# A change to a kernel

A Trainium2 kernel in raw Bass. Each change is traced through the code before it is run; then its result is given, and at the end why.

## The inputs

From the reference program:

~~~python
kernel_name = 'mk_xattn_seq_d4_seqx_r8_5ddb6a'
~~~

The reference program's inputs, by name, type and shape:

~~~text
x: float32 [16, 128, 256]
ctx_2048: float32 [16, 128, 256]
mask_BxS2_ik0: int32 [16, 128]
mask_1x1xSxS2_fc1: float32 [1, 1, 128, 128]
mask_Bx1xSxS2_ff1: float32 [16, 1, 128, 128]
L0_xattn_Wq: float32 [128, 128]
L0_xattn_Wk: float32 [128, 128]
L0_xattn_Wv: float32 [128, 128]
L0_xattn_Wo: float32 [128, 128]
L0_xattn_ln_q_g: float32 [128]
L0_xattn_ln_q_b: float32 [128]
L0_xattn_ln_kv_g: float32 [128]
L0_xattn_ln_kv_b: float32 [128]
L0_xattn_ffn_ln_g: float32 [128]
L0_xattn_ffn_ln_b: float32 [128]
L0_xattn_W1: float32 [128, 256]
L0_xattn_b1: float32 [256]
L0_xattn_W2: float32 [256, 128]
L0_xattn_b2: float32 [128]
L1_xattn_q_w: float32 [256, 256]
L1_xattn_q_b: float32 [256]
L1_xattn_kv_w: float32 [256, 512]
L1_xattn_kv_b: float32 [512]
L1_xattn_out_w: float32 [256, 256]
L1_xattn_out_b: float32 [256]
L1_xattn_postnorm_w: float32 [256]
L1_xattn_mlp_w1: float32 [256, 1024]
L1_xattn_mlp_b1: float32 [1024]
L1_xattn_mlp_w2: float32 [1024, 256]
L1_xattn_mlp_b2: float32 [256]
L2_xattn_ln1_scale: float32 [256]
L2_xattn_ln1_offset: float32 [256]
L2_xattn_wq1: float32 [256, 2048]
L2_xattn_bq1: float32 [2048]
L2_xattn_wk1: float32 [256, 2048]
L2_xattn_bk1: float32 [2048]
L2_xattn_wv1: float32 [256, 2048]
L2_xattn_bv1: float32 [2048]
L2_xattn_wo1: float32 [2048, 256]
L2_xattn_bo1: float32 [256]
L2_xattn_bias_k1: float32 [1, 1, 16, 128]
L2_xattn_bias_v1: float32 [1, 1, 16, 128]
L2_xattn_ln2_scale: float32 [256]
L2_xattn_ln2_offset: float32 [256]
L2_xattn_wq2: float32 [256, 2048]
L2_xattn_bq2: float32 [2048]
L2_xattn_wk2: float32 [256, 2048]
L2_xattn_bk2: float32 [2048]
L2_xattn_wv2: float32 [256, 2048]
L2_xattn_bv2: float32 [2048]
L2_xattn_wo2: float32 [2048, 256]
L2_xattn_bo2: float32 [256]
L2_xattn_bias_k2: float32 [1, 1, 16, 128]
L2_xattn_bias_v2: float32 [1, 1, 16, 128]
L2_xattn_ln_mlp_scale: float32 [256]
L2_xattn_ln_mlp_offset: float32 [256]
L2_xattn_w_fc1: float32 [256, 1024]
L2_xattn_b_fc1: float32 [1024]
L2_xattn_w_fc2: float32 [1024, 256]
L2_xattn_b_fc2: float32 [256]
L3_xattn_ln1_s: float32 [256]
L3_xattn_ln1_b: float32 [256]
L3_xattn_w_qkv: float32 [256, 768]
L3_xattn_b_qkv: float32 [768]
L3_xattn_w_ao: float32 [256, 256]
L3_xattn_b_ao: float32 [256]
L3_xattn_ln2_s: float32 [256]
L3_xattn_ln2_b: float32 [256]
L3_xattn_w_q: float32 [256, 256]
L3_xattn_b_q: float32 [256]
L3_xattn_w_kv: float32 [256, 512]
L3_xattn_b_kv: float32 [512]
L3_xattn_w_co: float32 [256, 256]
L3_xattn_b_co: float32 [256]
L3_xattn_ln3_s: float32 [256]
L3_xattn_ln3_b: float32 [256]
L3_xattn_w1: float32 [256, 1024]
L3_xattn_b1: float32 [1024]
L3_xattn_w2: float32 [1024, 256]
L3_xattn_b2: float32 [256]
~~~

## The kernel

This version passes the check below. Parts that the changes do not touch are left out, as marked.

~~~python
from contextlib import ExitStack
import numpy as np
import concourse.bass as bass
from concourse import mybir
F32 = mybir.dt.float32
BF16 = mybir.dt.bfloat16
I32 = mybir.dt.int32
ALU = mybir.AluOpType
ACT = mybir.ActivationFunctionType
AX = mybir.AxisListType.X
P = 128
B = 16
D = 256
S = 128
H = 16
BANK = 512
# ... lines 17 to 31 left out
COL_AT = {}
# ... lines 33 to 36 left out
ROW_LEN = {n: (S if n.startswith("l0") else D) for n in ROWS}
ROW_AT = {n: sum(ROW_LEN[m] for m in ROWS[:i]) for i, n in enumerate(ROWS)}
N_ROWS = sum(ROW_LEN.values())
class Bank:
    def __init__(self, ap, full, free, jobs):
        self.ap, self.full, self.free, self.jobs = ap, full, free, jobs
    def nth(self, step, job):
        return step * self.jobs + job + 1
class Step:
# ... lines 46 to 48 left out
    def times(self, count, more):
        return self.n * count + more
# ... lines 51 to 73 left out
def load_constants(c, l1_loaded):
    nc = c.nc
    loaded, made, shapes_loaded = (c.lasting(n) for n in ("constants_loaded", "constants_made", "shapes_loaded"))
    with nc.Block() as block:
        @block.sync
        def _(sync):
            sync.dma_start(c.shapes[:, :], c.dram["shapes"]).then_inc(shapes_loaded, 16)
            sync.dma_start(c.cols[:, :], c.dram["cols"]).then_inc(loaded, 16)
            sync.dma_start(c.rows[:, :], c.dram["rows"].rearrange("(a n) -> a n", a=1).to_broadcast([P, N_ROWS]))\
                .then_inc(loaded, 16)
            mine = [n for n in WEIGHTS_01 if n.startswith("l0")]
# ... lines 85 to 92 left out
        def _(pool):
# ... lines 94 to 106 left out
            pool.tensor_copy(c.select[:, :], c.shapes[:, 2 * H:]).then_inc(made, 1)
            pool.wait_ge(made, 11)
def inverse_root(pool, c, chain, at, value, out, eps, n):
    small = c.epsilons[:, 0 if eps == 1e-5 else 1:1 if eps == 1e-5 else 2].unsqueeze(1).to_broadcast([P, n, 1])
    pool.tensor_tensor(out=out, in0=value, in1=small, op=ALU.add).then_inc(chain, 1)
    pool.wait_ge(chain, at + 1)
    return pool.tensor_tensor(out=out, in0=out, in1=c.minus_half[:, 0:n].unsqueeze(2), op=ALU.pow)
def carry_wait(act, c):
    c.carried = (c.carried + 1) % 8
    act.activation(c.waiter_act[:, c.carried:c.carried + 1], c.minus_half[:, 0:1], ACT.Copy)
def norm_transposed(c, name, gamma, beta, add=False):
    nc = c.nc
    with ExitStack() as ctx:
        def sb(n, shape, dt=F32):
            return ctx.enter_context(nc.sbuf_tensor(f"{name}_{n}", shape, dt))
# ... lines 122 to 190 left out
        def _(act):
            def one(i, p, b):
                if add:
                    act.wait_ge(added[p].free, i + 1)
                    carry_wait(act, c)
                    act.activation(staged[:, p, :, :], c.acc[:, :, b, :], ACT.Copy).then_inc(acc_staged, 1)
                act.wait_ge(turned[p].full, i + 1)
                carry_wait(act, c)
                for t in range(2):
                    last = act.activation(c.nT[:, t, b, :], turned[p].ap[:, t * S:(t + 1) * S], ACT.Identity,
                                          bias=c.col(beta, t), scale=c.col(gamma, t))
                last.then_inc(turned[p].free, 1)
            steps(act, one)
def mlp(c, name, w1, b1, w2, func, width, hidden, finish):
# ... lines 205 to 209 left out
    with ExitStack() as ctx:
        def sb(n, shape, dt=F32):
            return ctx.enter_context(nc.sbuf_tensor(f"{name}_{n}", shape, dt))
# ... lines 213 to 276 left out
        def _(act):
            with act.Fori(0, groups // 2) as i:
                for p in range(2):
                    g = i * 2 + p
                    for f in range(ft):
                        bank = up[f % ups]
                        act.wait_ge(bank.full, bank.nth(g, f // ups))
                        act.activation(hT[:, p, f, :], bank.ap[:, :], func, bias=c.col(b1, f), scale=1.0)\
                            .then_inc(bank.free, 1)
        @block.vector
        def _(dve):
            with dve.Fori(0, groups // 2) as i:
                for p in range(2):
                    g = i * 2 + p
                    if channels:
                        bank = down[p]
                        dve.wait_ge(bank.full, i + 1)
                        dve.scalar_tensor_tensor(out=c.x_flat[:, bass.ds(g * BANK, BANK)], in0=bank.ap[:, :],
                                                 scalar=c.col("l0_b2", 0), in1=c.acc_flat[:, bass.ds(g * BANK, BANK)],
# ... lines 296 to 299 left out
                            b = g * 4 + n
                            dve.wait_ge(bias_added, b + 1)
                            dve.wait_ge(bank.full, g + 1)
                            dve.tensor_tensor(out=c.x[:, b, :], in0=c.x[:, b, :], in1=bank.ap[:, 0:D], op=ALU.add)\
                                .then_inc(bank.free, 1)
class Narrow:
    def __init__(self, name, channel_tiles, queries, keys, head_dim, scale, lag, early_jobs, back_jobs, schedule):
        self.name = name
        self.ct = channel_tiles
        self.nq, self.nk, self.dh = queries, keys, head_dim
        self.scale = scale
        self.qt, self.kt = queries // P, keys // P
        self.heads_a_tile = H // channel_tiles
        self.hq, self.hk = BANK // queries, BANK // keys
        self.score_jobs = self.qt * H // self.hk
        self.turned_jobs = self.kt * H // self.hq
        self.lag = lag
# ... lines 317 to 337 stand in the diff
    masked = z.name.startswith("l3")
    cross = z is LAYER3_CROSS
    with ExitStack() as ctx:
        def sb(n, shape, dt=F32):
            return ctx.enter_context(nc.sbuf_tensor(f"{z.name}_{n}", shape, dt))
        sems = []
        def sem(n):
            sems.append(ctx.enter_context(nc.semaphore(f"{z.name}_{n}")))
            return sems[-1]
        QK = sb("QK", [P, 2, z.ct * (z.nq + z.nk)])
        QT = [QK[:, p, 0:z.ct * z.nq].rearrange("p (t q) -> p t q", t=z.ct) for p in range(2)]
        KT = [QK[:, p, z.ct * z.nq:].rearrange("p (t k) -> p t k", t=z.ct) for p in range(2)]
        q_blocks = sb("q_blocks", [P, 2, H, z.nq])
        V = sb("V", [P, 2, z.kt, H, SLOT])
        neg_max_T = sb("neg_max_T", [P, 2, z.nq], BF16)
        width = z.ct * P
        q_bf = sb("q_bf", [P, z.ct, z.nq], BF16)
        k_blocks = sb("k_blocks", [P, H, z.nk], BF16)
        neg_max = sb("neg_max", [P, z.qt, H])
        neg_max_bf = sb("neg_max_bf", [P, z.qt, P], BF16)
        PT = sb("PT", [P, 3, BANK])
        ctx_den = sb("ctx_den", [P, 4, z.nq])
        rden = sb("rden", [P, z.qt, H, 1])
        ctx_q = sb("ctx_q", [P, z.qt, H, z.dh])
        ctx_T = sb("ctx_T", [P, z.ct, z.nq])
        x_T = sb("x_T", [P, 2, 4 * P])
        if l0:
# ... lines 365 to 367 left out
        if l1:
# ... lines 369 to 371 left out
            mask_row = sb("mask_row", [P, B, z.nk], BF16)
# ... lines 373 to 379 left out
        if l0 or l1:
            r = sb("r", [P, z.qt, width])
            rn = sb("rn", [P, z.qt, width])
            stats_b = sb("stats_b", [P, 2, 6])
            mean_var_b = sb("mean_var_b", [P, 2, 2])
            rstd_b = sb("rstd_b", [P, 2, 1])
        if l1 or cross:
            ctx_in = sb("ctx_in", [P, 2, 2, S])
        if masked:
            mask_in = sb("mask_in", [P, 2, 2, S])
            mask_mul = sb("mask_mul", [P, 2, 2, S])
            mask_add = sb("mask_add", [P, 2, 2, S])
            mask_left = sb("mask_left", [P, S])
            mask_parts = sb("mask_parts", [P, 2, 3, S], BF16)
            s_masked = sb("s_masked", [P, 2, BANK])
            s_biased = sb("s_biased", [P, 2, BANK])
            t_masked = sb("t_masked", [P, 3, BANK])
            t_shifted = sb("t_shifted", [P, 2, BANK])
        banks = [ctx.enter_context(nc.psum_tensor(f"{z.name}_psum{i}", [P, BANK], F32)) for i in range(8)]
# ... lines 399 to 405 stand in the diff
            context = group(6, "context", 1, 1)
            back = group(7, "back", 1, z.back_jobs)
        else:
            shifts = []
            context = [Bank(banks[4 + i], sem(f"context{i}_full"), sem(f"context{i}_free"), 1)
                       for i in range(2 if l0 else 1)]
            back = group(6, "back", 2, z.back_jobs)
        loaded = sem("loaded")
        set_up = sem("set_up")
        x_loaded = [sem(f"x_loaded{p}") for p in range(2)]
        mask_loaded = [sem(f"mask_loaded{p}") for p in range(2)]
        mask_made = sem("mask_made")
        mask_copied = sem("mask_copied")
        x_ready = sem("x_ready")
        stats_done = sem("stats_done")
        var_done = sem("var_done")
        rstd_done = sem("rstd_done")
# ... lines 423 to 425 left out
        ln_done = sem("ln_done")
        res_ready = sem("res_ready")
        blocks_ready = sem("blocks_ready")
        q_blocks_ready = sem("q_blocks_ready")
        s_ready = sem("s_ready")
        max_done = sem("max_done")
        probs_ready = sem("probs_ready")
        rden_done = sem("rden_done")
        stats_b_done = sem("stats_b_done")
        var_b_done = sem("var_b_done")
        rstd_b_part = sem("rstd_b_part")
        rstd_b_done = sem("rstd_b_done")
        rn_done = sem("rn_done")
        ctx.callback(clear_semaphores, nc, sems)
        block = ctx.enter_context(nc.Block())
        lag = z.lag
# ... lines 442 to 463 stand in the diff
        def all_heads(ap):
            return ap.unsqueeze(1).to_broadcast([P, 4, S])
        def out_evacuated(b):
            bk, k = K(OUT)
            return bk.free, bk.nth(b, k) + 1
        @block.sync
        def _(sync):
            for bk in front + turned + shifts + context + back:
                sync.sem_inc(bk.free, 1)
            if l1:
                sync.dma_start(mask_int[:, :], c.dram["mask_T"]).then_inc(loaded, 16)
                sync.dma_start(mask_row_int[:, :, :], c.dram["mask"].rearrange("(a b) s -> a b s", a=1))\
                    .then_inc(loaded, 16)
            if masked and not cross:
                sync.dma_start(mask_in[:, 0, :, :], c.dram["self_mask"].rearrange("w p s -> p w s"))\
                    .then_inc(loaded, 16)
            def load(b, p):
                if l0:
# ... lines 482 to 485 left out
                if l1 or cross:
# ... lines 487 to 491 left out
            if l0 or l1 or cross:
                for p in range(2):
                    load(p, p)
                with sync.Fori(1, B // 2) as i:
                    for p in range(2):
                        before = (i - 1) * 2 + p
                        if l0:
                            bk, k = F(T)
                            sync.wait_ge(bk.full, bk.nth(before, k))
                        else:
                            bk, k = F(V_JOBS[-1])
# ... lines 503 to 507 left out
        def _(pool):
# ... lines 509 to 512 left out
            if l1:
# ... lines 514 to 521 left out
            def make_masks(p, before):
                pool.tensor_tensor(out=mask_mul[:, p, :, :], in0=mask_in[:, p, :, :],
                                   in1=c.quarter[:, :].unsqueeze(2).to_broadcast([P, 2, S]), op=ALU.mult)\
# ... lines 525 to 527 left out
                left, one = mask_left[:, :], c.one[:, :].to_broadcast([P, S])
# ... lines 529 to 539 left out
            if masked and not cross:
                pool.wait_ge(loaded, 16)
                make_masks(0, 0)
            def begin(b, part):
                p = b.k % 2
                if part == 0 and l0:
# ... lines 546 to 548 left out
                if part == 0 and l1:
                    pool.tensor_copy(x_in[:, p, :], c.x[:, b.n, :]).then_inc(x_ready, 1)
                if part == 1 and not l1:
                    pool.wait_ge(var_done, b.n + 1)
                    n = 4 if l0 else 1
                    inverse_root(pool, c, rstd_part, b.n, mean_var[:, 0:n, 1:2], rstd[:, 0:n, :], 1e-5, n)\
                        .then_inc(rstd_done, 1)
                if part == 2 and l0:
# ... lines 557 to 562 left out
            def end(b, _, first):
                p = b.k % 2
                if l0:
                    return
                if not first:
                    bk, k = K(OUT)
                    pool.wait_ge(bk.free, b.times(bk.jobs, k + 2 - 2 * bk.jobs))
                    pool.tensor_tensor(out=c.waiter_pool[:, :], in0=c.one[:, :], in1=c.one[:, :], op=ALU.mult)
                pool.tensor_tensor(out=res[:, p, :], in0=c.x[:, b.n, :], in1=c.row(
                    "l1_out_b" if l1 else "l3_co_b" if cross else "l3_ao_b"), op=ALU.add).then_inc(res_ready, 1)
                if cross:
                    pool.wait_ge(mask_loaded[p], (b.n - p) * 8 + 16)
                    if not first:
                        bk = shifts[-1]
                        pool.wait_ge(bk.free, b.times(bk.jobs, 1 - bk.jobs))
                    make_masks(p, b.times(MASK_OPS, 0))
            def early(b, f):
                p = b.k % 2
# ... lines 581 to 597 stand in the diff
                    pool.wait_ge(bk.free, bk.nth(b.n, k) + 1)
                    p = b.k % 2 if cross else 0
                    pool.tensor_tensor(out=by_head(s_biased[:, j % 2, :]), in0=by_head(s_masked[:, j % 2, :]),
                                       in1=all_heads(mask_add[:, p, 0, :]), op=ALU.add).then_inc(s_ready, 1)
            def tail(b, m):
                if TAIL and m == OUT:
                    pool.wait_ge(var_b_done, b.n + 1)
                    n = z.qt
                    inverse_root(pool, c, rstd_b_part, b.n, mean_var_b[:, 0:n, 1:2], rstd_b[:, 0:n, :],
                                 1e-5 if l0 else 1e-6, n).then_inc(rstd_b_done, 1)
            stages = {"begin": begin, "early": early, "score": score, "tail": tail}
            def one_period(early_step, front_step, back_step):
                stages["end"] = lambda b, n: end(b, n, back_step is None)
                period(stages)(early_step, front_step, back_step)
            pipelined3(pool, B, 2, one_period)
        @block.tensor
        def _(pe):
            pe.wait_ge(set_up, 6 if l1 else 3)
            def early(b, f):
                p = b.k % 2
                bk, k = F(f)
                out = bk.ap
                if f == T:
                    if l1:
                        pe.wait_ge(x_ready, b.n + 1)
                    elif l0:
# ... lines 624 to 627 left out
                    for t in range(4 if l0 else 2):
                        src = x_in[:, p, t, :] if l0 else x_in[:, p, t * P:(t + 1) * P] if l1 else xn[:, t, :]
# ... lines 630 to 632 left out
                tk, t0 = F(T)
                pe.wait_ge(tk.free, tk.nth(b.n, t0) + 1)
                if l1 or cross:
# ... lines 636 to 640 left out
                if l0:
                    if f == K_JOB:
# ... lines 643 to 648 left out
                elif l1:
                    other = ctx_in[:, p, :, :]
                    if f == K_JOB:
                        for m in range(2):
                            for half, src in enumerate((other, own)):
# ... lines 654 to 657 left out
                    elif f == Q_JOB:
# ... lines 659 to 665 left out
                            last = pe.matmul(out[:, 0:D], src[:, t, :], w["l1_wv"][:, t, :],
                                             start=(t == 0), stop=(t == 1))
                else:
                    other = ctx_in[:, p, :, :] if cross else own
                    wq, wk, wv = (w["l3_wqc"], w["l3_wkc"], w["l3_wvc"]) if cross else (w["l3_wq"], w["l3_wk"], w["l3_wv"])
                    if f == K_JOB:
                        for j, (wt, src) in enumerate(((wq, own), (wk, other))):
                            for m in range(2):
                                for t in range(2):
                                    last = pe.matmul(out[:, (2 * j + m) * P:(2 * j + m + 1) * P],
                                                     wt[:, t, m * P:(m + 1) * P], src[:, t, :],
                                                     start=(t == 0), stop=(t == 1))
                    else:
                        for t in range(2):
                            last = pe.matmul(out[:, 0:D], other[:, t, :], wv[:, t, :], start=(t == 0), stop=(t == 1))
                last.then_inc(bk.full, 1)
            def score(b, j):
# ... lines 683 to 689 stand in the diff
                last = pe.matmul(bk.ap[:, :], q_bf[:, t, q * P:(q + 1) * P], k_blocks[:, h:h + z.hk, :],
                                 start=True, stop=not l1)
                if l1:
                    last = pe.matmul(bk.ap[:, :], c.ones_bf[:, :],
                                     mask_row[:, b.n, :].unsqueeze(1).to_broadcast([P, z.hk, z.nk]),
# ... lines 695 to 701 stand in the diff
                    last = pe.transpose(bk.ap[:, :].bitcast(BF16)[:, q * P:(q + 1) * P], neg_max_bf[:, q, :],
                                        c.ident_bf[:, :])
                last.then_inc(bk.full, 1)
# ... lines 705 to 711 stand in the diff
                        pe.wait_ge(bk.free, bk.nth(b.n, k) + 1)
                    pe.wait_ge(q_blocks_ready, b.times(z.ct, z.ct))
                    if masked:
                        pe.wait_ge(mask_made, b.times(MASK_OPS, MASK_OPS) if cross else MASK_OPS)
                if n < z.turned_jobs:
                    chunk, kt = n // z.kt, n % z.kt
                    h = chunk * z.hq
                    t = h // z.heads_a_tile
                    bk, k = turned[n % 2], n // 2
                    pe.wait_ge(bk.free, bk.nth(b.n, k))
                    last = pe.matmul(bk.ap[:, :], KT[p][:, t, kt * P:(kt + 1) * P], q_blocks[:, p, h:h + z.hq, :],
                                     start=True, stop=True)
                    if masked:
                        last.then_inc(bk.full, 1)
                        bk = shifts[n % 2]
                        pe.wait_ge(bk.free, bk.nth(b.n, k))
# ... lines 728 to 731 left out
                    for i in range(z.hq):
                        last = pe.matmul(bk.ap[:, i * z.nq:(i + 1) * z.nq],
                                         c.select16[:, h + i:h + i + 1].to_broadcast([P, P]), neg_max_T[:, p, :],
                                         start=False, stop=True, skip_group_check=True)
                    last.then_inc(bk.full, 1)
                if n >= lag:
                    m = n - lag
                    chunk, kt = m // z.kt, m % z.kt
                    pe.wait_ge(probs_ready, b.times(z.turned_jobs, m + 1))
                    for i in range(z.hq):
                        h = chunk * z.hq + i
                        g, j = h // 4, h % 4
                        cb, at = g * z.nq // BANK, g * z.nq % BANK
                        if kt == 0 and j == 0 and at == 0:
                            pe.wait_ge(context[cb].free, b.n + 1)
                        last = pe.matmul(context[cb].ap[j * SLOT:(j + 1) * SLOT, at:at + z.nq], V[:, p, kt, h, :],
                                         PT[:, m % 3, i * z.nq:(i + 1) * z.nq],
                                         start=(kt == 0), stop=(kt == z.kt - 1))
                    if kt == z.kt - 1 and (h + 1) * z.nq % (4 * BANK) == 0:
                        last.then_inc(context[cb].full, 1)
            def tail(b, m):
                bk, k = K(m)
# ... lines 754 to 762 left out
                elif m == CTX_T:
                    for j in TURN:
                        tb, tk = K(j)
# ... lines 766 to 768 left out
                    for i in range(2):
                        src = flat[:, i, :] if l0 else flat[:, 0, i * P:(i + 1) * P]
                        last = pe.transpose(out[:, i * P:(i + 1) * P], src, c.ident[:, :])
                elif m == OUT:
                    tb, tk = K(CTX_T)
                    pe.wait_ge(tb.free, tb.nth(b.n, tk) + 1)
                    pe.wait_ge(bk.free, bk.nth(b.n, k))
                    wo = c.w["l0_wo" if l0 else "l1_wo" if l1 else "l3_wco" if cross else "l3_wao"]
                    for q in range(z.qt):
                        for t in range(z.ct):
                            last = pe.matmul(out[:, q * width:(q + 1) * width], ctx_T[:, t, q * P:(q + 1) * P],
                                             wo[:, t, :], start=(t == 0), stop=(t == z.ct - 1 and not l0))
                        if l0:
                            last = pe.matmul(out[:, q * P:(q + 1) * P], x_T[:, b.k % 2, q * P:(q + 1) * P],
                                             c.ident[:, :], start=False, stop=True)
                else:
                    src = r
                    if m == TAIL[-1]:
                        pe.wait_ge(rn_done, b.n + 1)
                        src = rn
                    else:
                        ob, ok = K(OUT)
# ... lines 791 to 796 left out
            pipelined3(pe, B, 2, period({"early": early, "score": score, "turn": turn, "stream": stream, "tail": tail}))
        @block.scalar
        def _(act):
            act.wait_ge(set_up, 6 if l1 else 3)
            def early(b, f):
                p = b.k % 2
                bk, k = F(f)
                if f in V_JOBS:
                    return
                act.wait_ge(bk.full, bk.nth(b.n, k))
                if f == T:
                    if masked:
                        g, be = ("l3_ln2_g", "l3_ln2_b") if cross else ("l3_ln1_g", "l3_ln1_b")
                        for t in range(2):
                            last = act.activation(x_T[:, p, t * P:(t + 1) * P], bk.ap[:, t * P:(t + 1) * P], ACT.Identity,
                                                  bias=c.col(be, t), scale=c.col(g, t))
                    else:
# ... lines 814 to 830 stand in the diff
                if n >= z.turned_jobs:
                    return
                if l1 and n == 0:
                    act.activation(mask_step[:, :], mask_col[:, bass.ds(b.n, 1)], ACT.Copy).then_inc(mask_copied, 1)
                    act.wait_ge(mask_copied, b.n + 1)
                if masked:
                    act.wait_ge(shifts[n % 2].free, shifts[n % 2].nth(b.n, n // 2) + 1)
                    act.activation(PT[:, n % 3, :], t_shifted[:, n % 2, :], ACT.Exp).then_inc(probs_ready, 1)
                    return
                bk, k = turned[n % 2], n // 2
                act.wait_ge(bk.full, bk.nth(b.n, k))
                bias = mask_step[:, :] if l1 and n % z.kt == 0 else 0.0
                act.activation(PT[:, n % 3, :], bk.ap[:, :], ACT.Exp, bias=bias, scale=z.scale).then_inc(probs_ready, 1)
                act.wait_ge(probs_ready, b.times(z.turned_jobs, n + 1))
                act.sem_inc(bk.free, 1)
            def tail(b, m):
                bk, k = K(m)
                if m in TURN or m == OUT:
                    return
                act.wait_ge(bk.full, bk.nth(b.n, k))
                if m == CTX_T:
                    if l0:
                        last = act.activation(ctx_T[:, 0, :], bk.ap[:, 0:z.nq], ACT.Copy)
                    else:
                        name = "l1_v_b" if l1 else "l3_v_b2" if cross else "l3_v_b1"
                        for t in range(2):
                            last = act.activation(ctx_T[:, t, :], bk.ap[:, t * P:(t + 1) * P], ACT.Identity,
                                                  bias=c.col(name, t), scale=1.0)
                elif l0:
                    carry_wait(act, c)
                    if m == TAIL[-1]:
                        last = act.activation(c.nT_flat[:, bass.ds(b.n * 256, 256)], bk.ap[:, 0:256], ACT.Identity,
                                              bias=c.col("l0_ffn_b", 0), scale=c.col("l0_ffn_g", 0))
                    else:
                        last = act.activation(c.acc_flat[:, bass.ds(b.n * 256, 256)], bk.ap[:, 0:256], ACT.Copy)
                else:
                    carry_wait(act, c)
                    for t in range(2):
                        last = act.activation(c.nT[:, t, b.n, :], bk.ap[:, t * P:(t + 1) * P], ACT.Copy,
                                              scale=c.col("l1_post", t))
                last.then_inc(bk.free, 1)
            pipelined3(act, B, 2, period({"early": early, "stream": stream, "tail": tail}))
        @block.vector
        def _(dve):
            dve.wait_ge(set_up, 6 if l1 else 3)
            def begin(b, part):
                if l1:
                    return
                p = b.k % 2
                tiles = [x_in[:, p, t, :] for t in range(4)] if l0 else [c.x[:, b.n, :]]
                if part == 1:
                    if l0:
                        dve.wait_ge(x_ready, b.n + 1)
                    for t, x in enumerate(tiles):
# ... lines 885 to 891 left out
                if part == 2:
                    dve.wait_ge(rstd_done, b.n + 1)
                    for t, x in enumerate(tiles):
                        out = xn[:, t, :] if l0 else xn[:, 0:2, :].rearrange("p t c -> p (t c)")
# ... lines 896 to 898 left out
            def early(b, f):
# ... lines 900 to 902 left out
                bk, k = F(f)
                dve.wait_ge(bk.full, bk.nth(b.n, k))
                for t in range(2 if l0 else 1):
                    kt = t if l0 else f - V_JOBS[0]
                    src = bk.ap[:, t * width:(t + 1) * width].rearrange("p (h d) -> p h d", h=H)
                    last = dve.tensor_copy(V[:, p, kt, :, 0:z.dh], src)
                last.then_inc(bk.free, 1)
                if f == V_JOBS[0]:
                    bk, k = F(Q_JOB)
                    dve.wait_ge(bk.free, bk.nth(b.n, k) + 1)
                    for t in range(z.ct):
                        heads = slice(t * z.heads_a_tile, (t + 1) * z.heads_a_tile)
                        shape = [P, z.heads_a_tile, z.nq]
                        dve.tensor_tensor(out=q_blocks[:, p, heads, :],
                                          in0=QT[p][:, t, :].unsqueeze(1).to_broadcast(shape),
                                          in1=c.head_mask(z.dh)[:, heads].unsqueeze(2).to_broadcast(shape),
                                          op=ALU.mult).then_inc(q_blocks_ready, 1)
            def maximum(b, j, src):
                per_tile = H // z.hk
# ... lines 922 to 924 left out
            def score(b, j):
                bk, k = F(z.early_jobs + j)
                dve.wait_ge(bk.full, bk.nth(b.n, k))
                if not masked:
# ... lines 929 to 931 left out
                if cross:
                    dve.wait_ge(mask_made, b.times(MASK_OPS, MASK_OPS))
                dve.tensor_tensor(out=by_head(s_masked[:, j % 2, :]), in0=by_head(bk.ap[:, :]),
                                  in1=all_heads(mask_mul[:, p, 0, :]), op=ALU.mult).then_inc(bk.free, 1)
                if j > 0:
                    dve.wait_ge(s_ready, b.times(4, j))
                    maximum(b, j - 1, s_biased[:, (j - 1) % 2, :])
            def parts(b, _):
                if masked:
                    dve.wait_ge(s_ready, b.times(4, 4))
                    maximum(b, 3, s_biased[:, 1, :]).then_inc(max_done, 1)
                    dve.wait_ge(max_done, b.times(3, 1))
                else:
                    for j in (z.score_jobs - 2, z.score_jobs - 1):
                        bk, k = F(z.early_jobs + j)
                        dve.wait_ge(bk.free, bk.nth(b.n, k) + 1)
                    dve.sem_inc(max_done, 1)
                dve.tensor_copy(neg_max_bf[:, :, 0:H], neg_max[:, :, :]).then_inc(max_done, 1)
                dve.wait_ge(max_done, b.times(3, 2))
# ... lines 951 to 957 stand in the diff
                bk, k = shifts[n % 2], n // 2
                dve.wait_ge(bk.full, bk.nth(b.n, k))
                tb = turned[n % 2]
                dve.wait_ge(tb.free, tb.nth(b.n, k) + 1)
                if n >= 2:
                    dve.wait_ge(probs_ready, b.times(4, n - 1))
                dve.tensor_tensor(out=t_shifted[:, n % 2, :], in0=t_masked[:, n % 3, :], in1=bk.ap[:, :],
                                  op=ALU.add).then_inc(bk.free, 1)
            def stream(b, n):
                if masked:
                    if n < z.turned_jobs:
                        p = b.k % 2 if cross else 0
                        bk, k = turned[n % 2], n // 2
                        dve.wait_ge(bk.full, bk.nth(b.n, k))
                        dve.tensor_tensor(out=by_head(t_masked[:, n % 3, :]), in0=by_head(bk.ap[:, :]),
                                          in1=all_heads(mask_mul[:, p, 1, :]), op=ALU.mult).then_inc(bk.free, 1)
                    if 1 <= n <= z.turned_jobs:
                        shift(b, n - 1)
                for i, cb in enumerate(context):
                    if n == (z.turned_jobs * (i + 1)) // len(context) + lag - 1:
                        dve.wait_ge(cb.full, b.n + 1)
                        per = 4 // len(context)
                        dve.tensor_copy(ctx_den[:, i * per:(i + 1) * per, :].rearrange("p g q -> p (g q)"),
                                        cb.ap[:, 0:per * z.nq]).then_inc(cb.free, 1)
            def tail(b, m):
                p = b.k % 2
                bk, k = K(m)
                if m in TURN:
                    q = m - TURN[0]
                    dve.wait_ge(bk.full, bk.nth(b.n, k))
                    slots = bk.ap[:, :].rearrange("p (h s) -> p h s", h=H)
                    dve.reciprocal(rden[:, q, :, :], slots[:, :, z.dh:z.dh + 1]).then_inc(rden_done, 1)
                    dve.wait_ge(rden_done, b.times(z.qt, q + 1))
                    dve.tensor_tensor(out=ctx_q[:, q, :, :], in0=slots[:, :, 0:z.dh],
                                      in1=rden[:, q, :, :].to_broadcast([P, H, z.dh]), op=ALU.mult).then_inc(bk.free, 1)
                elif m == OUT:
                    dve.wait_ge(bk.full, bk.nth(b.n, k))
                    if masked:
# ... lines 996 to 999 left out
                    if l0:
# ... lines 1001 to 1005 left out
                    if l0:
# ... lines 1007 to 1019 left out
                    else:
                        dve.tensor_tensor_reduce(out=rn[:, 0, :], in0=r[:, 0, :], in1=r[:, 0, :], scale=1.0 / D,
# ... lines 1022 to 1026 left out
            pipelined3(dve, B, 2, period({"begin": begin, "early": early, "score": score, "parts": parts, "turn": turn,
                                          "stream": stream, "tail": tail}))
def extra_scores(c, a):
    nc = c.nc
    with ExitStack() as ctx:
        def sb(n, shape, dt=F32):
            return ctx.enter_context(nc.sbuf_tensor(f"l2x{a}_{n}", shape, dt))
# ... lines 1034 to 1037 left out
        W = H * P
        wq = sb("wq", [P, 2, W])
        vectors = sb("vectors", [P, 4, W])
        U = sb("U", [P, 2, H])
        offset = sb("offset", [P, H])
# ... lines 1043 to 1047 left out
        def _(sync):
            sync.dma_start(wq[:, :, :], c.dram[f"l2_wq{a}"].rearrange("(t p) n -> p t n", p=P)).then_inc(loaded, 16)
            sync.dma_start(vectors[:, :, :], c.dram[f"l2_rows{a}"].rearrange("(a v) n -> a v n", a=1)
                           .to_broadcast([P, 4, W])).then_inc(loaded, 16)
        @block.gpsimd
        def _(pool):
# ... lines 1054 to 1056 left out
            for t in range(2):
                pool.tensor_copy(c.acc[:, t, :, :].rearrange("p b s -> p (b s)"),
                                 c.col(f"l2_bo{a}", t).to_broadcast([P, B * S])).then_inc(done, 1)
        @block.vector
        def _(dve):
# ... lines 1062 to 1068 left out
            for t in range(2):
                dve.tensor_reduce(U[:, t, :], wq[:, t, :].rearrange("p (h d) -> p h d", h=H), AX, ALU.add)\
                    .then_inc(summed, 1)
            dve.tensor_reduce(offset[:, :], vectors[:, 0, :].rearrange("p (h d) -> p h d", h=H), AX, ALU.add)\
# ... lines 1073 to 1075 left out
            dve.tensor_tensor(out=c.extra[:, :, :], in0=psum[:, 0:B * H].rearrange("p (b h) -> p h b", h=H),
                              in1=offset[:, :].unsqueeze(2).to_broadcast([P, H, B]), op=ALU.add).then_inc(done, 1)
        @block.tensor
        def _(pe):
            pe.wait_ge(summed, 2)
            for b in range(B):
                for t in range(2):
                    last = pe.matmul(psum[:, b * H:(b + 1) * H], c.nT[:, t, b, :], U[:, t, :],
                                     start=(t == 0), stop=(t == 1))
            last.then_inc(scored, 1)
def wide_heads(c, a):
    nc = c.nc
    G = 4
    T = G * S
    scale = float(P) ** -0.5
    steps = H * G
    with ExitStack() as ctx:
        def sb(n, shape, dt=F32):
            return ctx.enter_context(nc.sbuf_tensor(f"l2h{a}_{n}", shape, dt))
# ... lines 1095 to 1099 left out
        QT = sb("QT", [P, 2, T])
        KT = sb("KT", [P, 2, T])
        q_bf = sb("q_bf", [P, T], BF16)
# ... lines 1103 to 1140 left out
        def _(sync):
# ... lines 1142 to 1148 left out
            with sync.Fori(1, H // 2) as i:
# ... lines 1150 to 1157 left out
        def _(pe):
# ... lines 1159 to 1180 left out
            def scores(s):
                pe.wait_ge(copied, s.times(2, 2))
                pe.wait_ge(s_bank.free, s_bank.nth(s.n, 0))
                for i in range(G):
                    last = pe.matmul(s_bank.ap[:, i * S:(i + 1) * S], q_bf[:, i * S:(i + 1) * S],
                                     k_bf[:, i * S:(i + 1) * S], start=True, stop=True)
                last.then_inc(s_bank.full, 1)
            def turn_shift(s):
                pe.wait_ge(max_done, s.times(OPS, OPS - 2))
# ... lines 1190 to 1192 left out
            def scores_T(s):
# ... lines 1194 to 1196 left out
                for i in range(G):
                    cols = slice(i * S, (i + 1) * S)
                    pe.matmul(t_bank.ap[:, cols], KT[:, p, cols], QT[:, p, cols], start=True, stop=False)
                    last = pe.matmul(t_bank.ap[:, cols], c.select4[:, i:i + 1].to_broadcast([P, P]), shift_T[:, p, :],
# ... lines 1201 to 1227 left out
            def both(fr, bk):
                if bk is not None:
                    scores_T(bk)
                if fr is not None:
                    q_or_k(fr, 0)
                    q_or_k(fr, 1)
                if bk is not None:
                    context(bk)
                if fr is not None:
                    values(fr)
                if bk is not None:
                    turn_context(bk)
                if fr is not None:
                    scores(fr)
                if bk is not None:
                    output(bk, 0)
                    output(bk, 1)
                if fr is not None:
# ... lines 1246 to 1248 left out
        def _(act):
            def vectors(s):
                at = COL_AT[f"l2_bq{a}"][0]
                act.activation(head_vectors[:, (s.k // G) % 2, :, :],
                               c.cols[:, at:at + 4 * H].rearrange("p (v h) -> p v h", v=4)[:, :, bass.ds(head(s), 1)],
                               ACT.Copy).then_inc(vectors_ready, 1)
# ... lines 1255 to 1257 left out
            def q_or_k(s, which):
                bk = (q_bank, k_bank)[which]
                dst = (QT, KT)[which][:, s.k % 2, :]
                act.wait_ge(bk.full, s.n + 1)
                act.activation(dst, bk.ap[:, :], ACT.Identity, bias=vector(s, which),
                               scale=1.0).then_inc(bk.free, 1)
            def probs(s):
                act.wait_ge(t_bank.full, t_bank.nth(s.n, 0))
                act.activation(PT[:, :], t_bank.ap[:, :], ACT.Exp, scale=scale).then_inc(t_bank.free, 1)
            def extra(s):
                act.wait_ge(max_done, s.times(OPS, OPS))
                act.activation(extra_prob[:, s.k % 2, :], extra_arg[:, s.k % 2, :], ACT.Exp, scale=scale)\
                    .then_inc(extra_ready, 1)
            def context(s):
                act.wait_ge(t_bank.full, t_bank.nth(s.n, 1))
                act.activation(ctx_T[:, :], t_bank.ap[:, :], ACT.Identity, bias=vector(s, 3), scale=1.0)\
                    .then_inc(t_bank.free, 1)
            def both(fr, bk):
                if bk is not None:
                    probs(bk)
                if fr is not None:
# ... lines 1279 to 1282 left out
                if bk is not None:
                    context(bk)
                if fr is not None:
# ... lines 1286 to 1288 left out
        def _(dve):
            dve.wait_ge(set_up, 2)
            def copies(s):
                for bk, dst, src in ((q_bank, q_bf, QT), (k_bank, k_bf, KT)):
                    dve.wait_ge(bk.free, s.n + 2)
                    dve.tensor_copy(dst[:, :], src[:, s.k % 2, :]).then_inc(copied, 1)
            def values(s):
                dve.wait_ge(v_bank.full, s.n + 1)
                bias = c.value_bias[:, bass.ds(head(s) * P, P)].unsqueeze(1).to_broadcast([P, G, P])
                dve.tensor_tensor(out=V[:, s.k % 2, :, 0:P], in0=v_bank.ap[:, :].rearrange("p (i d) -> p i d", i=G),
                                  in1=bias, op=ALU.add).then_inc(v_bank.free, 1)
            def maxima(s):
# ... lines 1301 to 1307 left out
                dve.wait_ge(max_done, s.times(OPS, 1))
                dve.tensor_scalar(out=shift[:, 0:G], in0=max_all[:, :], scalar1=-1.0, scalar2=None, op0=ALU.mult)\
                    .then_inc(max_done, 1)
                dve.wait_ge(max_done, s.times(OPS, 2))
# ... lines 1312 to 1315 left out
                dve.wait_ge(max_done, s.times(OPS, 4))
                dve.tensor_tensor(out=extra_arg[:, p, :], in0=extra_arg[:, p, :], in1=shift[:, G:2 * G], op=ALU.add)\
                    .then_inc(max_done, 1)
                dve.wait_ge(max_done, s.times(OPS, 5))
# ... lines 1320 to 1323 left out
            def context(s):
                p = s.k % 2
                dve.wait_ge(extra_ready, s.n + 1)
                for j, bk in enumerate(pv_bank):
                    two = slice(2 * j, 2 * j + 2)
                    pv = bk.ap[:, 0:2 * (P + 1)].rearrange("p (i d) -> p i d", i=2)
                    dve.wait_ge(bk.full, s.n + 1)
                    dve.tensor_tensor(out=den[:, two].unsqueeze(2), in0=extra_prob[:, p, two].unsqueeze(2),
                                      in1=pv[:, :, P:P + 1], op=ALU.add).then_inc(den_done, 1)
                    dve.wait_ge(den_done, s.times(4, 2 * j + 1))
                    dve.reciprocal(rden[:, two], den[:, two]).then_inc(den_done, 1)
                    dve.wait_ge(den_done, s.times(4, 2 * j + 2))
                    dve.tensor_tensor(out=ctx_q[:, two, :], in0=pv[:, :, 0:P],
                                      in1=rden[:, two].unsqueeze(2).to_broadcast([P, 2, P]), op=ALU.mult)\
# ... lines 1338 to 1343 left out
            def both(fr, bk):
                if fr is not None:
                    copies(fr)
                if bk is not None:
                    context(bk)
                if fr is not None:
                    values(fr)
                    maxima(fr)
                if bk is not None:
                    output(bk, 0)
                    output(bk, 1)
                if fr is not None:
                    turned_shift(fr)
            pipelined(dve, steps, 8, both)
def build(nc, dram, out):
    c = Chip()
    c.nc, c.dram, c.out = nc, dram, out
    with ExitStack() as ctx:
        def sb(n, shape, dt=F32):
            return ctx.enter_context(nc.sbuf_tensor(n, shape, dt))
# ... lines 1364 to 1382 left out
        c.shapes = sb("shapes", [P, 2 * H + H + 4])
        c.select = sb("select", [P, H + 4], BF16)
        c.select16 = c.select[:, 0:H]
        c.select4 = c.select[:, H:H + 4]
        def col(name, t):
            at, n = COL_AT[name]
            return c.cols[:, at + t:at + t + 1]
        def row(name):
            return c.rows[:, ROW_AT[name]:ROW_AT[name] + ROW_LEN[name]]
        def pair(name):
            return c.rows[:, ROW_AT[name]:ROW_AT[name] + 2 * S].rearrange("p (s c) -> p s c", s=2).unsqueeze(2)\
                .to_broadcast([P, 2, 2, S])
        def head_mask(dim):
            return c.shapes[:, 0:H] if dim == 8 else c.shapes[:, H:2 * H]
        c.col, c.row, c.pair, c.head_mask = col, row, pair, head_mask
# ... lines 1398 to 1401 left out
        with ExitStack() as early:
            for name in WEIGHTS_01:
                shape = WEIGHTS_01[name]
                c.w[name] = early.enter_context(nc.sbuf_tensor(name, list(shape), F32))
            load_constants(c, l1_loaded)
            with nc.sbuf_tensor("pos", [P, 4, P], F32) as pos:
                c.pos = pos
                load_positions(c)
                narrow_attention(c, LAYER0)
            mlp(c, "l0_mlp", c.w["l0_w1"], "l0_b1", c.w["l0_w2"], ACT.Gelu, P, 2 * P, "channels")
            narrow_attention(c, LAYER1)
            mlp(c, "l1_mlp", c.w["l1_w1"], "l1_b1", c.w["l1_w2"], ACT.Gelu_apprx_tanh, D, FF, "l1_b2")
        with ExitStack() as late:
            for name in WEIGHTS_23:
                c.w[name] = late.enter_context(nc.sbuf_tensor(name, list(WEIGHTS_23[name]), F32))
            with ExitStack() as two:
                c.ctx_T_flat = two.enter_context(nc.sbuf_tensor("ctx_T_all", [P, 2 * B * S], F32))
                c.ctx_T = c.ctx_T_flat[:, :].rearrange("p (t b s) -> p t b s", t=2, b=B)
                c.value_bias = two.enter_context(nc.sbuf_tensor("value_bias", [P, H * P], F32))
                c.extra = two.enter_context(nc.sbuf_tensor("extra", [P, H, B], F32))
# ... lines 1422 to 1428 left out
            narrow_attention(c, LAYER3_SELF)
            narrow_attention(c, LAYER3_CROSS)
# ... lines 1431 to 1468 left out
def laid_out(i):
# ... lines 1470 to 1479 left out
    def tiles(w):
        return w.reshape(-1, P, w.shape[1]).transpose(1, 0, 2)
# ... lines 1482 to 1509 left out
    for n in (1, 2):
# ... lines 1511 to 1516 left out
        by_head = [g[f"L2_xattn_w{v}{n}"].reshape(2, P, H, P).transpose(2, 1, 0, 3).reshape(H, P, D) for v in "qkv"]
        a[f"l2_heads{n}"] = np.stack(by_head + [g[f"L2_xattn_wo{n}"].reshape(H, P, D)], 1)
# ... lines 1519 to 1528 left out
    p, h = np.arange(P)[:, None], np.arange(H)[None, :]
# ... lines 1530 to 1533 left out
def kernel(**inputs):
# ... lines 1535 to 1538 left out
    dram = {k: nc.dram_tensor(f"in_{k}", v.shape, mybir.dt.from_np(v.dtype), kind="ExternalInput").ap()
# ... lines 1540 to 1544 left out
~~~

## The check

Each version is built for the chip and then run in the instruction-level simulator with its race detector on. The run must end, and the outputs must be finite and agree with the reference within bounds. A version can fail by a data race, a semaphore race, a deadlock, NaN or inf, wrong values, a read of memory that it has not written, or a refusal by the build. The simulator fills memory that was never written with NaN and refuses most reads of bytes that still belong to an earlier tile.

## Change 1, to the kernel above

~~~diff
--- before.py
+++ after.py
@@ -317,21 +317,19 @@
         self.early_jobs = early_jobs
         self.back_jobs = back_jobs
         self.schedule = schedule.split()
-LAYER0 = Narrow("l0", 1, 256, 256, 8, 8.0 ** -0.5, 1, 3, 7, """
-    stream0 score0 stream1 score1 begin0 stream2 score2 stream3 score3 begin1 stream4 score4 stream5 score5 begin2
-    stream6 score6 stream7 score7 stream8 score8 stream9 score9 stream10 stream11 stream12 stream13 stream14
-    stream15 stream16
-    tail1 score10 tail2 score11 tail3 score12 score13 tail4 score14 tail5 score15 early0 early1 parts tail6
-    turn early2 end""")
-LAYER1 = Narrow("l1", 2, 128, 256, 16, 1.0 / 16, 1, 5, 5, """
-    stream0 score0 begin0 stream1 score1 begin1 stream2 score2 begin2 stream3 score3 stream4 score4 stream5 stream6
-    stream7 stream8
-    tail1 score5 score6 tail2 score7 early0 early1 tail3 early2 parts tail4 early3 turn early4 end""")
+LAYER0 = Narrow("l0", 1, 256, 256, 8, 8.0 ** -0.5, 1, 3, 6, """
+    tail1 begin0 stream0 begin1 tail2 stream1 tail3 stream2 begin2 stream3 tail4 stream4 early0 tail5
+    stream5 tail6 early1 stream6 early2 stream7 stream8 score0 score1 stream9 score2 score3 stream10 score4 score5
+    stream11 score6 score7 stream12 score8 score9 stream13 score10 score11 stream14 score12 score13
+    stream15 score14 score15 parts stream16 turn end""")
+LAYER1 = Narrow("l1", 2, 128, 256, 16, 1.0 / 16, 1, 5, 4, """
+    tail1 begin0 stream0 tail2 early0 stream1 early1 tail3 stream2 early2 stream3 tail4 early3 early4
+    stream4 score0 stream5 score1 score2 stream6 score3 score4 stream7 score5 score6 score7 parts stream8 turn end""")
 SCHEDULE3 = """
-    stream0 score0 begin0 stream1 score1 begin1 stream2 score2 begin2 stream3 score3 stream4 stream5
-    tail1 early0 tail2 parts early1 tail3 turn early2 end"""
-LAYER3_SELF = Narrow("l3s", 2, 128, 128, 16, 1.0, 2, 3, 4, SCHEDULE3)
-LAYER3_CROSS = Narrow("l3c", 2, 128, 128, 16, 1.0, 2, 3, 4, SCHEDULE3)
+    tail1 begin0 begin1 stream0 begin2 tail2 stream1 early0 tail3 end stream2 early1 early2 stream3
+    score0 stream4 score1 score2 stream5 score3 parts turn"""
+LAYER3_SELF = Narrow("l3s", 2, 128, 128, 16, 1.0, 2, 3, 3, SCHEDULE3)
+LAYER3_CROSS = Narrow("l3c", 2, 128, 128, 16, 1.0, 2, 3, 3, SCHEDULE3)
 def narrow_attention(c, z):
     nc = c.nc
     l0, l1 = z is LAYER0, z is LAYER1
@@ -399,7 +397,7 @@
         def group(at, what, n, jobs):
             return [Bank(banks[at + i], sem(f"{what}{i}_full"), sem(f"{what}{i}_free"), -(-(jobs - i) // n))
                     for i in range(n)]
-        front = group(0, "front", 2, z.early_jobs + z.score_jobs)
+        front = group(0, "front", 2, z.early_jobs + z.score_jobs + 1)
         turned = group(2, "turned", 2, z.turned_jobs)
         if masked:
             shifts = group(4, "shifts", 2, z.turned_jobs)
@@ -442,22 +440,21 @@
         def F(f):
             return front[f % 2], f // 2
         def K(m):
-            return back[m % len(back)], m // len(back)
+            return back[(m - 1) % len(back)], (m - 1) // len(back)
         def period(stages):
-            def run(early_step, front_step, back_step):
-                at = {"begin": early_step, "early": early_step, "end": early_step,
-                      "score": front_step, "parts": front_step, "turn": front_step,
-                      "stream": back_step, "tail": back_step}
+            def run(front_step, middle_step, back_step):
                 for entry in z.schedule:
                     stage = entry.rstrip("0123456789")
-                    if stage in stages and at[stage] is not None:
-                        stages[stage](at[stage], int(entry[len(stage):] or 0))
+                    step = {"stream": middle_step, "tail": back_step}.get(stage, front_step)
+                    if stage in stages and step is not None:
+                        stages[stage](step, int(entry[len(stage):] or 0))
             return run
+        N_JOB = z.early_jobs + z.score_jobs
         T, Q_JOB, K_JOB, V_JOBS = 0, (2 if l1 else 1), (1 if l1 else 1), ([3, 4] if l1 else [2])
         TURN = list(range(1, 1 + z.qt))
         CTX_T = z.qt + 1
         OUT = CTX_T + 1
-        TAIL = list(range(OUT + 1, z.back_jobs))
+        TAIL = list(range(OUT + 1, z.back_jobs + 1))
         MASK_OPS = 6
         def by_head(ap):
             return ap.rearrange("p (h s) -> p h s", h=4)
@@ -581,17 +578,14 @@
                 if f == 0:
                     return
                 if f == V_JOBS[0]:
-                    for job in {Q_JOB, K_JOB}:
-                        bk, k = F(job)
-                        pool.wait_ge(bk.free, bk.nth(b.n, k) + 1)
-                    for t in range(z.ct):
-                        heads = slice(t * z.heads_a_tile, (t + 1) * z.heads_a_tile)
-                        shape = [P, z.heads_a_tile, z.nk]
+                    bk, k = F(K_JOB)
+                    pool.wait_ge(bk.free, bk.nth(b.n, k) + 1)
+                    for h in range(0, H, 4):
+                        heads, shape = slice(h, h + 4), [P, 4, z.nk]
                         pool.tensor_tensor(out=k_blocks[:, heads, :],
-                                           in0=KT[p][:, t, :].unsqueeze(1).to_broadcast(shape),
+                                           in0=KT[p][:, h // z.heads_a_tile, :].unsqueeze(1).to_broadcast(shape),
                                            in1=c.head_mask(z.dh)[:, heads].unsqueeze(2).to_broadcast(shape),
                                            op=ALU.mult).then_inc(blocks_ready, 1)
-                    pool.tensor_copy(q_bf[:, :, :], QT[p]).then_inc(blocks_ready, 1)
             def score(b, j):
                 if masked:
                     bk, k = F(z.early_jobs + j)
@@ -683,7 +677,10 @@
                 per_tile = H // z.hk
                 q, h = j // per_tile, j % per_tile * z.hk
                 if j == 0:
-                    pe.wait_ge(blocks_ready, b.times(1 + z.ct, 1 + z.ct))
+                    qb, qk = F(Q_JOB)
+                    pe.wait_ge(qb.free, qb.nth(b.n, qk) + 1)
+                if q == 0 and h % 4 == 0:
+                    pe.wait_ge(blocks_ready, b.times(4, 1 + h // 4))
                 bk, k = F(z.early_jobs + j)
                 pe.wait_ge(bk.free, bk.nth(b.n, k))
                 t = h // z.heads_a_tile
@@ -695,7 +692,7 @@
                                      start=False, stop=True)
                 last.then_inc(bk.full, 1)
             def turn(b, _):
-                bk, k = K(0)
+                bk, k = F(N_JOB)
                 pe.wait_ge(max_done, b.times(3, 3))
                 pe.wait_ge(bk.free, bk.nth(b.n, k))
                 for q in range(z.qt):
@@ -705,7 +702,7 @@
             def stream(b, n):
                 p = b.k % 2
                 if n == 0:
-                    bk, k = K(0)
+                    bk, k = F(N_JOB)
                     pe.wait_ge(bk.free, bk.nth(b.n, k) + 1)
                     for job in V_JOBS:
                         bk, k = F(job)
@@ -814,17 +811,22 @@
                         n = 4 if l0 else 2
                         last = act.activation(x_T[:, p, 0:n * P], bk.ap[:, 0:n * P], ACT.Copy)
                 elif l0:
+                    act.activation(q_bf[:, 0, :], bk.ap[:, 0:z.nq], ACT.Copy)
                     last = act.activation(QK[:, p, :], bk.ap[:, :], ACT.Copy)
                 elif l1:
                     dst, name = (QT[p], "l1_q_b") if f == Q_JOB else (KT[p], "l1_k_b")
                     n = z.nq if f == Q_JOB else z.nk
                     for t in range(2):
+                        if f == Q_JOB:
+                            act.activation(q_bf[:, t, :], bk.ap[:, t * n:(t + 1) * n], ACT.Identity,
+                                           bias=c.col(name, t), scale=1.0)
                         last = act.activation(dst[:, t, :], bk.ap[:, t * n:(t + 1) * n], ACT.Identity,
                                               bias=c.col(name, t), scale=1.0)
                 else:
-                    for j, (dst, name) in enumerate(((QT[p], "l3_q_b"), (KT[p], "l3_k_b"))):
+                    for j, (dst, name) in enumerate(((KT[p], "l3_k_b"), (QT[p], "l3_q_b"), (q_bf, "l3_q_b"))):
+                        at = 2 * P if j == 0 else 0
                         for t in range(2):
-                            last = act.activation(dst[:, t, :], bk.ap[:, (2 * j + t) * P:(2 * j + t + 1) * P],
+                            last = act.activation(dst[:, t, :], bk.ap[:, at + t * P:at + (t + 1) * P],
                                                   ACT.Identity, bias=c.col(name + ("2" if cross else "1"), t), scale=1.0)
                 last.then_inc(bk.free, 1)
             def stream(b, n):
@@ -951,7 +953,7 @@
                 dve.tensor_tensor(out=neg_max_bf[:, :, H:2 * H], in0=neg_max[:, :, :], in1=neg_max_bf[:, :, 0:H],
                                   op=ALU.subtract).then_inc(max_done, 1)
             def turn(b, _):
-                bk, k = K(0)
+                bk, k = F(N_JOB)
                 dve.wait_ge(bk.full, bk.nth(b.n, k))
                 dve.tensor_copy(neg_max_T[:, b.k % 2, :], bk.ap[:, :].bitcast(BF16)[:, 0:z.nq]).then_inc(bk.free, 1)
             def shift(b, n):
~~~

### Trace

1. Hunks in order.
 - The three schedules are rewritten and `back_jobs` goes 7→6, 5→4, 4→3.
 - `front` gains one job a step.
 - `K(m)` is shifted by one.
 - `period` maps begin/early/score/parts/turn/end to the first step, stream to the middle one and tail to the back one.
 - `N_JOB` is new and the `TAIL` bound grows by one.
 - Pool builds `k_blocks` in four pieces and drops its copy into `q_bf`.
 - PE `score` waits on Q_JOB's `free` and on `blocks_ready` piecewise.
 - `turn` (PE, DVE) and `stream` 0 use `F(N_JOB)`.
 - ACT writes `q_bf` and reorders the layer 3 evacuations.

2. Schedule completeness. Layer 0: 2·16/2 = 16 scores, 16 turned jobs, lag 1, so stream0..16 and score0..15; all are listed, with tail1..6. Layer 1: 8 scores, 8 turned jobs, stream0..8, tail1..4. Layer 3: 4 scores, lag 2, stream0..5, tail1..3. No entry is missing or doubled.

3. Bank arithmetic for `front`. Layer 0 has 3+16+1 = 20 jobs, 10 a bank; `N_JOB` = 19 is front[1], index 9, directly after score14 (job 17, index 8). PE waits `free` ≥ 10n+10, which is the initial 1 plus 10n+9 evacuations. Layer 1: 14 jobs, 7 each, `N_JOB` 13 is front[1] index 6. Layer 3: 8 jobs, 4 each, `N_JOB` 7 is front[1] index 3. DVE's `turn` increments `free`, so job 1 of the next step finds nth(n+1,0). Every job fits its count.

4. Bank arithmetic for `back`. Layer 0: m = 1..6 gives back0/0, back1/0, back0/1, back1/1, back0/2, back1/2, three a bank. `TAIL` = range(5,7) = [5,6]. Layer 1: [4], two a bank. Layer 3: one bank, indices 0..2, `TAIL` empty. Pool's `end` waits n·jobs+k+2−2·jobs; in layer 3, with jobs 3 and k 2, that is 3(n−2)+4, the count after OUT of step n−2. The formula survives.

5. What does `end` see as `first`? `one_period` still tests `back_step is None`. The body of `pipelined3` is left out; its three positional steps served early, front and back, taken as n, n−1, n−2, so steps 0 and 1 skip the wait. `end` in layer 3 stands after `tail3`, so the OUT it waits for is earlier on DVE's queue.

6. Can any engine wait on a later entry? Every engine walks the same list, so a producer must stand no later than its consumer. `stream0` of step n−1 needs `N_JOB`, V jobs and `q_blocks_ready` of n−1: all from the previous period. `tail1` of n−2 needs its context evacuation, DVE stream16/8/5, also previous. Within the period: T waits for begin2 (in layer 1 for begin0), K for early0's evacuation, score0 for early1/early2, `parts` for the last score, `turn` for `parts`. Layer 1 puts early3 and early4 before score0. Pool's masked `score` follows DVE's multiply of the same entry. PE stream n in layer 3 wants probs n−2, whose shift DVE does at stream n−1. No backward edge appears.

7. `k_blocks`. Four operations a step, h = 0,4,8,12, tile h // heads_a_tile (8 or 16), output [P,4,nk]. PE waits 4n+1+h//4 when q == 0 and h%4 == 0. With hk = 2 that is j = 0,2,4,6, and j = 1 (heads 2,3) lies inside piece 0; with hk = 4 every j. For n = 15 the last wait is 64, the total. The removed Q_JOB wait served only the removed copy. Is the overwrite ordered against score n−1? Pool waits K_JOB `free` of n, from ACT after PE's K job n, which follows score n−1 on PE; the Trainium skill states that matmuls complete in program order.

8. `q_bf` has one slot and is now written by ACT. Its old readers are score n−1, ahead of PE's Q job n, whose `full` ACT awaits. The new reader waits `qb.nth(b.n, qk) + 1`. In layers 0 and 1 the increment sits on the `QK`/`QT` activation after the `q_bf` one, in layer 3 on the last `q_bf` write itself; ScalarE's queue is strict FIFO by the Trainium skill. Types: PSUM fp32 in, bf16 SBUF out, legal for ACT. Shapes: layer 0 [P,256] from columns 0:256.

9. Layer 3 column choice. PE places wq at columns 0..255 (j = 0) and wk at 256..511. ACT's j = 0 is K with `at = 2 * P`; j = 1,2 are Q with `at = 0`. The values match, and K's bias name goes with K.

10. Does the later `stream` break double buffers? V, QK and `q_blocks` of step n share a slot with n−2, whose stream ended in the previous period. V's and QK's writers wait for `full` of a PE job of step n, after that stream in PE order. `neg_max_T[p]` is written only after PE's `turn` n. Those reads are closed.

11. `x_T` in layer 0 is tighter: ACT's T evacuation of n overwrites the slot that OUT of n−2 reads in the same period. The list has `tail4` (OUT), then `stream4 early0`, so PE issues OUT first and ACT waits T `full`.

12. `ctx_den` has one slot and is now carried over a period. Stream of n−1 overwrites it on DVE at n = 8 and 16 (layer 0), 8, or 5. Before that DVE's tail1 (and tail2) of n−2 waited for `bk.full` of the transposes reading it. The reader's own wait is in left-out lines.

13. Cross masks. `make_masks` for n rewrites slot p last used at n−2. Pool waits shifts[1].free ≥ 2(n−1)+1, all shifts through n−2, which on DVE come after that step's score multiplies. The masks are now consumed by score n in the same period: DVE waits `mask_made` ≥ 6n+6 before its multiply, and Pool's read of `mask_add` follows that multiply's `bk.free`. Self masks are made before the loop, and DVE meets `rstd_done` from Pool before its first score.

14. PSUM: `turn` writes front[1] only after score14 / 6 / 2 was evacuated, so no second engine is on that bank. The masked `back` bank 7 loses a job only. No allocation changes size.

15. The riskiest new accesses are ACT's `q_bf` write and the `ctx_den` carry-over; the first is closed by `pe.wait_ge(qb.free, ...)` with PE order, the second by DVE's `tail` wait on `bk.full`. No fault was found; what remains is in left-out waits written for the old stage distances. The forecast is a pass.

Verdict before the run: it passes the check (chance of passing: 84 in 100).

### Result

The version deadlocked.

~~~text
DeadlockException: Deadlock detected!
simulate(): machine quiescent with 24 timeline(s) still parked — deadlock:
  core 0 I-10490: parked on SemWait { wait: SyncWait { sync_type: semaphore, id: 172, ant_name: Some("l3s_front1_free"), wait_mode: sem_ge_imm, wait_value: Some(6), wait_reg: None }, receive_overhead_ns: 35 }
  core 0 I-10709: parked on SemWait { wait: SyncWait { sync_type: semaphore, id: 172, ant_name: Some("l3s_front1_free"), wait_mode: sem_ge_imm, wait_value: Some(6), wait_reg: None }, receive_overhead_ns: 12 }
  core 0 I-11160: parked on SemWait { wait: SyncWait { sync_type: semaphore, id: 166, ant_name: Some("l3s_shifts0_free"), wait_mode: sem_ge_imm, wait_value: Some(3), wait_reg: None }, receive_overhead_ns: 8 }
[cut]
~~~

## Trying a fix

In `l3s`, `front1_free` at 6 is job 1 of step 1 evacuated: 1·4+0+1, plus 1. `shifts0_free` at 3 fits ACT's `stream2` of step 0: 0·2+1+1, plus 1. The cut message names no engines. ACT's `stream2` waits for `shift(b, 2)`, which DVE issues only at `stream3`. DVE first meets `early2`, whose `q_blocks` build waits for job 1's evacuation, and ACT does that in `early1`, behind its parked `stream2`. The new `SCHEDULE3` order `stream2 early1 early2 stream3` closes this cycle. A repair must put a `stream` entry between `early1` and `early2`. Moving both behind `stream3` would recreate the cycle with `shift(b, 3)`. Both layer 3 attentions share the list; layers 0 and 1 have no shifts.

~~~diff
--- before.py
+++ after.py
@@ -327,5 +327,5 @@
     stream4 score0 stream5 score1 score2 stream6 score3 score4 stream7 score5 score6 score7 parts stream8 turn end""")
 SCHEDULE3 = """
-    tail1 begin0 begin1 stream0 begin2 tail2 stream1 early0 tail3 end stream2 early1 early2 stream3
+    tail1 begin0 begin1 stream0 begin2 tail2 stream1 early0 tail3 end stream2 early1 stream3 early2
     score0 stream4 score1 score2 stream5 score3 parts turn"""
 LAYER3_SELF = Narrow("l3s", 2, 128, 128, 16, 1.0, 2, 3, 3, SCHEDULE3)
~~~

DVE now issues `shift(b, 2)` before `early2`, so ACT leaves `stream2` and evacuates job 1. ACT's `stream3` then needs DVE's `stream4`, and everything DVE meets before it, `early2` and `score0`, rests on ACT's `early1`, already passed. PE's `stream3` needs only probabilities from ACT's `stream1`. Counts and allocations stay the same. The remaining risk is a fault in `l3c` or in left-out waits that the deadlock hid. Chance of passing: 85 in 100.

The patched version passed the check.

The run confirms that the reordered line ends the deadlock reported in `l3s`, and that `l3c`, which shares the list, also completes; the patched version was not run on a chip. It cures the fault, and gives up only having `early2` ahead of `stream3`. The cause's "must" is too strong: both entries behind `stream4`, with `score0` behind them, would also do, since ACT returns there. The forecast's "needs only" is false: PE's `stream3` also waits for `turned[1].free` and `shifts[1].free`.

## Why change 1 failed

A wait must not need work queued behind itself through another engine. That follows from the code plus the strict FIFO queues that the Trainium skill gives ScalarE and VectorE, so a chip would hang too (not run). Before the change the `early` entries stood after `stream5`, and nothing that DVE met between `stream2` and `stream3` needed later ACT work.

The trace in hindsight. Step 6 went wrong: "No backward edge appears." Its test, that a producer must stand no later than its consumer in the shared list, would have exposed the edge, but for the shifts it was applied only to PE's masked lag ("whose shift DVE does at stream n−1") and not to ACT's own wait for that shift. The test's "must" is itself too strong: a producer may stand later if nothing it has to pass first needs work behind the consumer's wait.

ACT needs shift n at entry n, while DVE's `if 1 <= n <= z.turned_jobs:` delivers it at entry n+1. That edge already pointed forward in the passing kernel. Listing DVE's entries between `stream2` and `stream3` would have reached the Q_JOB wait, `dve.wait_ge(bk.free, bk.nth(b.n, k) + 1)`, whose increment is ACT's `early1`.

Step 15's "No fault was found" falls with it, and so does its claim that what remains is in left-out waits: the waits of this cycle are printed. The bank counts of step 3 hold. The patched version keeps the forward edge and takes the blocking entry out of its way.

To carry over. When a schedule shared by several engines is reordered, find each wait whose producer runs at a later entry, and check that nothing the producing engine must pass to reach that later entry needs, directly or through other engines, work that the waiting engine has queued behind its wait.
